# A change to a kernel

A Trainium2 kernel in raw Bass. Each change is traced through the code before it is run; then its result is given, and at the end why.

## The inputs

The reference program's inputs, by name, type and shape:

~~~text
L0_attn_x: float32 [4, 512, 128]
L0_attn_Wq: float32 [128, 128]
L0_attn_bq: float32 [128]
L0_attn_Wk: float32 [128, 128]
L0_attn_bk: float32 [128]
L0_attn_Wv: float32 [128, 128]
L0_attn_bv: float32 [128]
L0_attn_Wl: float32 [128, 128]
L0_attn_bl: float32 [128]
L0_attn_Wo: float32 [128, 128]
L0_attn_bo: float32 [128]
L0_ffn_W_r: float32 [128, 128]
L0_ffn_W_k: float32 [128, 128]
L0_ffn_W_v: float32 [128, 128]
L0_ffn_mu_r: float32 [128]
L0_ffn_mu_k: float32 [128]
~~~

## The kernel

This version passes the check below. Parts that the changes do not touch are left out, as marked.

~~~python
import concourse.bass as bass
from concourse import mybir
from contextlib import ExitStack
def sandwich_kernel(nc, x, Wq, bq, Wk, bk, Wv, bv, Wl, bl, Wo, bo, W_r, W_k, W_v, mu_r, mu_k, out):
    fp32 = mybir.dt.float32
    bf16 = mybir.dt.bfloat16
    u32 = mybir.dt.uint32
    ALU = mybir.AluOpType
    ACT = mybir.ActivationFunctionType
    AX = mybir.AxisListType
    ds = bass.ds
    NB, T, E = x.shape
    H = 16
    D = E // H
    P = 128
    NT = T // P
    GH = 4
    NG = H // GH
    BLK = NG * NT
    LEAD = 6
    PARTS = 3
    ROWS = PARTS * PARTS * D
    KMAX = 96
    KEXP = KMAX + PARTS
    QUAD = 32
    SCALE = float(D) ** -0.5
    EPS = 1e-5
    MINUS_ONES = 0xBF80BF80
    ctx = ExitStack()
    with ctx:
        def sb(name, shape, dt=fp32):
            return ctx.enter_context(nc.sbuf_tensor(name, shape, dt))
        def pb(name, shape, dt=fp32):
            return ctx.enter_context(nc.psum_tensor(name, shape, dt))
        def sem(name):
            return ctx.enter_context(nc.semaphore(name))
        CYC = 2 * PARTS - 1
        q_scr = nc.dram_tensor("q_scr", [NB, CYC, D, H, T], bf16, kind="Internal").ap()
        k_scr = nc.dram_tensor("k_scr", [NB, PARTS, D, H, T], bf16, kind="Internal").ap()
        ident = sb("ident", [P, P])
        ident_b = sb("ident_b", [P, P], bf16)
        w_in = sb("w_in", [P, 9, E])
        WQ, WK, WV, WL, WO, WR, WKF, WVF = range(8)
        w_T = sb("w_T", [P, 5, E])
        T_WK, T_WV, T_WR, T_WKF, T_WVF = range(5)
        w_kl = sb("w_kl", [P, 2, E])
        vec = sb("vec", [P, 8])
        V_BQ, V_BK, V_BV, V_BL, V_MR, V_MK = range(6)
# ... lines 49 to 52 left out
        bout = sb("bout", [P, NT, E])
        neghalf = sb("neghalf", [P, NT])
        eps = sb("eps", [P, NT])
        one = sb("one", [P, 1])
        minus = sb("minus", [P, NT])
        idle = sb("idle", [P, 1])
        x_all = sb("x_all", [P, NB, NT * E])
# ... lines 60 to 68 left out
        kf = sb("kf", [P, T])
# ... lines 70 to 72 left out
        QS = [sb(f"QS{g}", [P, GH, T], bf16) for g in range(NG)]
        KS = [sb(f"KS{g}", [P, GH, T], bf16) for g in range(NG)]
# ... lines 75 to 77 left out
        MC = GH * NT
# ... lines 79 to 81 left out
        o_sb = sb("o_sb", [P, T])
        rsum = sb("rsum", [P, NT, GH])
        oq = sb("oq", [P, NT, H, D])
        oT = sb("oT", [P, T])
        ysb = sb("ysb", [P, NT, E])
        st_y = sb("st_y", [P, NT, 6])
        mv_y = sb("mv_y", [P, NT, 2])
        ve_y = sb("ve_y", [P, NT])
        rs_y = sb("rs_y", [P, NT])
        nm_y = sb("nm_y", [P, NT])
        nb_y = sb("nb_y", [P, NT])
        zy = sb("zy", [P, NT, E])
        x1 = sb("x1", [P, NT, E])
        st_1 = sb("st_1", [P, NT, 6])
        mv_1 = sb("mv_1", [P, NT, 2])
        ve_1 = sb("ve_1", [P, NT])
        rs_1 = sb("rs_1", [P, NT])
        nm_1 = sb("nm_1", [P, NT])
        nb_1 = sb("nb_1", [P, NT])
        x1h = sb("x1h", [P, NT, E])
        xs = sb("xs", [P, 1 + T])
        dx = sb("dx", [P, T])
        xr = sb("xr", [P, T])
        xk = sb("xk", [P, T])
        krelu = sb("krelu", [P, T])
        kact = sb("kact", [P, T])
        er = sb("er", [P, NT * E])
        rr = sb("rr", [P, NT * E])
        f_sb = sb("f_sb", [P, NT, E])
        st_f = sb("st_f", [P, NT, 6])
        mv_f = sb("mv_f", [P, NT, 2])
        ve_f = sb("ve_f", [P, NT])
        rs_f = sb("rs_f", [P, NT])
        nm_f = sb("nm_f", [P, NT])
        nb_f = sb("nb_f", [P, NT])
        zf = sb("zf", [P, NT, E])
        out_sb = sb("out_sb", [P, NT, E])
        psA = pb("psA", [P, 2, 2, T])
        psB = pb("psB", [P, 2, T])
        psO = pb("psO", [P, T])
        psM = pb("psM", [P, T])
# ... lines 123 to 158 left out
        WW = CYC + PARTS
        ld = [sem(f"ld{g}") for g in range(NG)]
        LW = PARTS + 1
# ... lines 162 to 173 left out
        pv_done = sem("pv_done")
        o_tak = sem("o_tak")
        on_rdy = sem("on_rdy")
        o_rec = sem("o_rec")
        on_tak = sem("on_tak")
# ... lines 179 to 181 left out
        y_tak = sem("y_tak")
        y_st = sem("y_st")
        y_ve = sem("y_ve")
        y_rs = sem("y_rs")
        y_nm = sem("y_nm")
        y_nb = sem("y_nb")
        y_z = sem("y_z")
        x1_rdy = sem("x1_rdy")
        x1_st = sem("x1_st")
        x1_ve = sem("x1_ve")
        x1_rs = sem("x1_rs")
        x1_nm = sem("x1_nm")
        x1_nb = sem("x1_nb")
        x1_h = sem("x1_h")
        x1T_rdy = sem("x1T_rdy")
        x1T_tak = sem("x1T_tak")
        d_rdy = sem("d_rdy")
        xk_rdy = sem("xk_rdy")
        xr_rdy = sem("xr_rdy")
        kf_rdy = sem("kf_rdy")
        kf_tak = sem("kf_tak")
        ka_rdy = sem("ka_rdy")
        r_rdy = sem("r_rdy")
        r_tak = sem("r_tak")
        r_add = sem("r_add")
        r_rec = sem("r_rec")
        f_rdy = sem("f_rdy")
        f_tak = sem("f_tak")
        f_st = sem("f_st")
        f_ve = sem("f_ve")
        f_rs = sem("f_rs")
        f_nm = sem("f_nm")
        f_nb = sem("f_nb")
        f_z = sem("f_z")
        out_rdy = sem("out_rdy")
        out_wr = sem("out_wr")
        JOBS = [("F", "on-1", on_tak, NG, 0), ("M", "m1", m_tak, NG, 2), ("F", "oT", oT_tak, 1, 0),
                ("F", "y", y_tak, 1, 0), ("N", "on0", on_tak, NG, 1), ("M", "m2", m_tak, NG, 3),
                ("F", "x1T", x1T_tak, 1, 0), ("N", "on1", on_tak, NG, 2), ("M", "m3", m_tak, NG, 4),
                ("F", "kf", kf_tak, 1, 0), ("F", "r", r_tak, 1, 0), ("F", "f", f_tak, 1, 0),
                ("N", "on2", on_tak, NG, 3), ("L", "m4", m_tak, NG, 5)]
        def job_before(b, job, first, last):
            have = [j for j in JOBS if not (first and j[0] == "F") and not (last and j[0] == "L")]
            at = [j[1] for j in have].index(job)
            if not at:
                return m_tak, b * NG + 1
            _, _, taken, a, c = have[at - 1]
            return taken, b * a + c
        def later(n):
            return not isinstance(n, int) or n > 0
        TAIL = BLK - LEAD
        def score_bank(n, i, last):
            if last and n >= TAIL and i >= 2:
                return psA[:, 0, i - 2, :]
            return psB[:, i % 2, :]
        block = ctx.enter_context(nc.Block())
        @block.sync
        def _(sp):
            def load_x(b):
                sp.dma_start(x_all[:, b, :].rearrange("p (t c) -> p t c", t=NT),
                             x[b, :, :].rearrange("(t p) c -> p t c", p=P)).then_inc(s_xin[b], 16)
            load_x(0)
            for i, w in ((WQ, Wq), (WK, Wk), (WV, Wv), (WL, Wl)):
                sp.dma_start(w_in[:, i, :], w[:, :]).then_inc(s_w[i], 16)
            for i, v in ((V_BQ, bq), (V_BK, bk), (V_BV, bv), (V_BL, bl), (V_MR, mu_r), (V_MK, mu_k)):
                sp.dma_start(vec[:, i:i + 1], v.rearrange("(p a) -> p a", a=1)).then_inc(s_vec, 16)
            sp.dma_start(bo_row[:, :], bo.rearrange("(a n) -> a n", a=1)).then_inc(s_vec, 16)
            def write_parts(b):
                for scr, parts, slots, first, second, third in ((q_scr, qp, CYC, q_tak, q_p1, q_p2),
                                                                (k_scr, kp, PARTS, k_tak, k_p1, k_p2)):
                    for i, (made, count) in enumerate(((first, 2 * b + 2), (second, b + 1), (third, b + 1))):
                        sp.wait_ge(made, count)
                        for slot in range(i, slots, PARTS):
                            sp.dma_start(scr[b, slot, :, :, :].rearrange("d h n -> h d n"),
                                         parts[:, b % 2, i, :]).then_inc(qk_wr[b], 16)
            def load_group(b, g):
# ... lines 258 to 264 left out
                sp.dma_start(KS[g][0:ROWS, :, :].rearrange("p h n -> p (h n)"),
                             k_src.rearrange("a i d h n -> a (i d) (h n)")
                             .broadcast_to([PARTS, PARTS * D, GH * T])).then_inc(ld[g], 16)
            def put_maxima(n, g):
                sp.wait_ge(m_tak, n + 1)
                sp.dma_start(QS[g][KMAX:KEXP, :, :].rearrange("p h n -> p (h n)"),
                             mmT[:, :]).then_inc(m_in, 16)
            def store(b):
                sp.wait_ge(out_rdy, b + 1)
                sp.dma_start(out[ds(b, 1), :, :].rearrange("a (t p) c -> (a p) t c", p=P),
                             out_sb[:, :, :]).then_inc(out_wr, 16)
            for b in range(1, NB):
                load_x(b)
            write_parts(0)
            sp.wait_ge(qk_wr[0], 16 * WW)
            for g in range(NG):
                sp.wait_ge(s_padp, (1, 2, 5, 8)[g])
                if g < 2:
                    sp.wait_ge(s_padv, 2 * g + 2)
                load_group(0, g)
            write_parts(1)
            write_parts(2)
            put_maxima(0, 0)
            write_parts(3)
            for b in range(1, NB):
                sp.wait_ge(qk_wr[b], 16 * WW)
            def batch(b, first, last):
                for g in range(NG):
                    if g < NG - 1 or not last:
                        put_maxima(b * NG + (g + 1), (g + 1) % NG)
                    if not last:
                        sp.wait_ge(b_rdy, b * (BLK * GH) + GH * NT * (g + 1))
                        load_group(b + 1, g)
                if not first:
                    store(b - 1)
            batch(0, True, False)
            with sp.Fori(1, NB - 1) as i:
                batch(i, False, False)
            batch(NB - 1, False, True)
            store(NB - 1)
            sp.wait_ge(out_wr, 16 * NB)
        @block.gpsimd
        def _(pool):
            steps = [0]
            def link(ins):
                steps[0] += 1
                ins.then_inc(s_const, 1)
                pool.wait_ge(s_const, steps[0])
            link(nc.gpsimd.memset(ident[:, :], 0.0))
            link(nc.gpsimd.affine_select(out=ident[:, :], in_=ident[:, :], compare_op=ALU.not_equal,
                                         fill=1.0, base=0, pattern=[[-1, P]], channel_multiplier=1))
            nc.gpsimd.tensor_copy(ident_b[:, :], ident[:, :]).then_inc(s_ident, 1)
            for dst, value in ((neghalf, -0.5), (eps, EPS), (one, 1.0), (minus, -1.0)):
                last = nc.gpsimd.memset(dst[:, :], value)
            link(last)
            def copy(dst, src, free):
                return nc.gpsimd.tensor_tensor(dst, src, one[:, :].broadcast_to([P, free]), ALU.mult)
            def rstd_x(b):
                pool.wait_ge(x_st, (b + 1) * (2 * NT))
                nc.gpsimd.tensor_tensor(ve_x[:, b, :], mv_x[:, b, :, 1], eps[:, :],
                                        ALU.add).then_inc(x_ve, 1)
                pool.wait_ge(x_ve, b + 1)
                nc.gpsimd.tensor_tensor(rs_x[:, b, :], ve_x[:, b, :], neghalf[:, :],
                                        ALU.pow).then_inc(x_rs, 1)
            def scale_and_shift(b, stats, mv, ve, rs, nm, nb, v_sem, r_sem, m_sem, b_sem):
                pool.wait_ge(stats, (b + 1) * (2 * NT))
                nc.gpsimd.tensor_tensor(ve[:, :], mv[:, :, 1], eps[:, :], ALU.add).then_inc(v_sem, 1)
                nc.gpsimd.tensor_tensor(nm[:, :], mv[:, :, 0], minus[:, :], ALU.mult).then_inc(m_sem, 1)
                pool.wait_ge(v_sem, b + 1)
                nc.gpsimd.tensor_tensor(rs[:, :], ve[:, :], neghalf[:, :], ALU.pow).then_inc(r_sem, 1)
                pool.wait_ge(m_sem, b + 1)
                pool.wait_ge(r_sem, b + 1)
                nc.gpsimd.tensor_tensor(nb[:, :], nm[:, :], rs[:, :], ALU.mult).then_inc(b_sem, 1)
            def split_qk(b):
                for full, rest, parts, taken, r1, p2 in ((qf, qr, qp, q_tak, q_r1, q_p2),
                                                         (kf, kr, kp, k_tak, k_r1, k_p2)):
                    pool.wait_ge(taken, b * 2 + 2)
                    pool.wait_ge(p2, b)
                    nc.gpsimd.tensor_tensor(rest[:, :], full[:, :], parts[:, b % 2, 0, :],
                                            ALU.subtract).then_inc(r1, 1)
                for rest, parts, p1, p2 in ((qr, qp, q_p1, q_p2), (kr, kp, k_p1, k_p2)):
                    pool.wait_ge(p1, b + 1)
                    nc.gpsimd.tensor_tensor(parts[:, b % 2, 2, :], rest[:, :], parts[:, b % 2, 1, :],
                                            ALU.subtract).then_inc(p2, 1)
            def v_group(b, g, first):
                if not first:
                    pool.wait_ge(pv_done, b * BLK + (NT * (g + 1) - BLK))
                v = v_st[:, ds(b, 1), :].rearrange("p a (t h d) -> p (a t) h d", t=NT, h=H)
                nc.gpsimd.tensor_tensor(Vg[:, g, :, :, 0:D], v[:, :, GH * g:GH * (g + 1), :],
                                        one[:, :].unsqueeze(2).unsqueeze(3).broadcast_to([P, NT, GH, D]),
                                        ALU.mult).then_inc(vg_rdy, 1)
            pads = [0]
            def pad(ap, value):
                pads[0] += 1
                nc.gpsimd.memset(ap.rearrange("p h n -> p (h n)").bitcast(u32), value)\
                    .then_inc(s_padp, 1)
                pool.wait_ge(s_padp, pads[0])
            def split_maxima(n, g):
                pool.wait_ge(a_max, (n + 1) * (2 * NT))
                if later(n):
                    pool.wait_ge(m_rdy, n)
# ... lines 366 to 387 left out
            split_qk(1)
            pool.wait_ge(v_tak, 1)
            for g in range(NG):
                v_group(0, g, True)
# ... lines 392 to 394 left out
            def batch(b, first, last):
                if not first:
                    v_group(b, NG - 1, False)
                split_maxima(b * NG + 1, 1)
                if not first:
                    scale_and_shift(b - 1, y_st, mv_y, ve_y, rs_y, nm_y, nb_y, y_ve, y_rs, y_nm, y_nb)
                split_maxima(b * NG + 2, 2)
                if not first:
                    add_x(b - 1)
                if not last:
                    v_group(b + 1, 0, False)
                if not first:
                    scale_and_shift(b - 1, x1_st, mv_1, ve_1, rs_1, nm_1, nb_1, x1_ve, x1_rs, x1_nm,
                                    x1_nb)
                    subtract_previous(b - 1)
                if not last:
                    v_group(b + 1, 1, False)
                split_maxima(b * NG + 3, 3)
                if not first:
                    square(b - 1)
                if not last:
                    v_group(b + 1, 2, False)
                    split_maxima(b * NG + 4, 0)
                if not first:
                    finish(b - 1)
            def add_x(e):
                pool.wait_ge(y_z, e + 1)
                nc.gpsimd.tensor_tensor(x1[:, :, :].rearrange("p t c -> p (t c)"),
                                        x_all[:, ds(e, 1), :].rearrange("p a n -> p (a n)"),
                                        zy[:, :, :].rearrange("p t c -> p (t c)"),
                                        ALU.add).then_inc(x1_rdy, 1)
            def subtract_previous(e):
                pool.wait_ge(x1T_tak, e + 1)
                nc.gpsimd.tensor_tensor(dx[:, :], xs[:, 1:1 + T], xs[:, 0:T],
                                        ALU.subtract).then_inc(d_rdy, 1)
            def square(e):
                pool.wait_ge(kf_tak, e + 1)
                nc.gpsimd.tensor_tensor(kact[:, :], krelu[:, :], krelu[:, :],
                                        ALU.mult).then_inc(ka_rdy, 1)
            def finish(e):
                scale_and_shift(e, f_st, mv_f, ve_f, rs_f, nm_f, nb_f, f_ve, f_rs, f_nm, f_nb)
                pool.wait_ge(f_z, e + 1)
                if later(e):
                    pool.wait_ge(out_wr, e * 16)
                nc.gpsimd.tensor_tensor(out_sb[:, :, :], x1[:, :, :], zf[:, :, :],
                                        ALU.add).then_inc(out_rdy, 1)
            batch(0, True, False)
            with pool.Fori(1, NB - 1) as i:
                batch(i, False, False)
            batch(NB - 1, False, True)
            e = NB - 1
            scale_and_shift(e, y_st, mv_y, ve_y, rs_y, nm_y, nb_y, y_ve, y_rs, y_nm, y_nb)
            add_x(e)
            scale_and_shift(e, x1_st, mv_1, ve_1, rs_1, nm_1, nb_1, x1_ve, x1_rs, x1_nm, x1_nb)
            subtract_previous(e)
            square(e)
            finish(e)
        @block.scalar
        def _(act):
            for i, w in ((WO, Wo), (WR, W_r), (WKF, W_k), (WVF, W_v)):
                act.dma_start(w_in[:, i, :], w[:, :]).then_inc(s_w[i], 16)
            act.wait_ge(s_wt, 5)
            nc.scalar.copy(w_T[:, 0:4, :].rearrange("p a n -> p (a n)"), psA[:, 0, 0, :])\
                .then_inc(s_wtc, 1)
            nc.scalar.copy(w_T[:, 4, :], psA[:, 0, 1, 0:E]).then_inc(s_wtc, 1)
            def take_xT(b):
                act.wait_ge(xT_rdy, b + 1)
                if b >= 2:
                    act.wait_ge(v_rdy, b - 1)
                nc.scalar.copy(xhT[:, b % 2, :], psB[:, 0, :]).then_inc(xT_tak, 1)
            def take_parts(b, ps, full, parts, bias, ready, r1, taken):
                act.wait_ge(ready, b + 1)
                if b >= 1:
                    act.wait_ge(r1, b)
                if b >= 2:
                    act.wait_ge(qk_wr[b - 2], 16 * WW)
                nc.scalar.activation(full[:, :], ps[:, :], ACT.Identity, bias=bias).then_inc(taken, 1)
                nc.scalar.activation(parts[:, b % 2, 0, :], ps[:, :], ACT.Identity,
                                     bias=bias).then_inc(taken, 1)
            def take_q(b):
                take_parts(b, psO, qf, qp, vec[:, V_BQ:V_BQ + 1], q_rdy, q_r1, q_tak)
            def take_k(b):
                take_parts(b, psM, kf, kp, b_kl[:, 0:1], k_rdy, k_r1, k_tak)
            def second_part(b, rest, parts, r1, p1):
                act.wait_ge(r1, b + 1)
                nc.scalar.copy(parts[:, b % 2, 1, :], rest[:, :]).then_inc(p1, 1)
            def take_v(b):
                act.wait_ge(v_rdy, b + 1)
                nc.scalar.copy(v_st[:, b, :], psB[:, 1, :]).then_inc(v_tak, 1)
            take_xT(0)
            act.wait_ge(s_wkl, 2)
            nc.scalar.copy(w_kl[:, :, :].rearrange("p a n -> p (a n)"), psA[:, 1, 0, 0:2 * E])\
                .then_inc(s_wklc, 1)
            act.wait_ge(s_vec, 16 * 7)
            take_q(0)
            act.wait_ge(s_bklc, 2)
            take_k(0)
            take_v(0)
# ... lines 493 to 499 left out
            def take_maxima(n):
                act.wait_ge(m_rdy, n + 1)
                if later(n):
                    act.wait_ge(m_in, n * 16)
                nc.scalar.copy(mmT[:, :], psM_b[0:PARTS * MC, 0:P]).then_inc(m_tak, 1)
            def take_o(n):
                act.wait_ge(pv_done, (n + 1) * NT)
                if later(n):
                    act.wait_ge(on_rdy, n)
                nc.scalar.copy(o_sb[:, :], psO[:, :]).then_inc(o_tak, 1)
            def take_oT(e):
                act.wait_ge(oT_rdy, e + 1)
                nc.scalar.copy(oT[:, :], psM[:, :]).then_inc(oT_tak, 1)
            def take_x1T(e):
                act.wait_ge(x1T_rdy, e + 1)
                nc.scalar.copy(xs[:, 1:1 + T], psM[:, :]).then_inc(x1T_tak, 1)
            def take_kf(e):
                act.wait_ge(kf_rdy, e + 1)
                nc.scalar.activation(krelu[:, :], psM[:, :], ACT.Relu).then_inc(kf_tak, 1)
            def take_r(e):
                act.wait_ge(r_rdy, e + 1)
                nc.scalar.activation(er[:, :], psM[:, :], ACT.Exp, scale=-1.0).then_inc(r_tak, 1)
            take_maxima(0)
            def normalise_rows(e, src, dst, rs, nb, shifts, done, before):
                act.wait_ge(shifts, e + 1)
                if before is not None and later(e):
                    act.wait_ge(before, e)
                for t in range(NT):
                    last = nc.scalar.activation(dst[:, t, :], src[:, t, :], ACT.Identity,
                                                scale=rs[:, t:t + 1], bias=nb[:, t:t + 1])
                last.then_inc(done, 1)
            def normalise_y(e):
                normalise_rows(e, ysb, zy, rs_y, nb_y, y_nb, y_z, x1_rdy)
            def normalise_x1(e):
                normalise_rows(e, x1, x1h, rs_1, nb_1, x1_nb, x1_h, None)
            def normalise_f(e):
                normalise_rows(e, f_sb, zf, rs_f, nb_f, f_nb, f_z, out_rdy)
            def exponentials(b, n, i, last):
                act.wait_ge(b_rdy, b * (BLK * GH) + (n * GH + i + 1))
                if n >= 2 or later(b):
                    act.wait_ge(pv_done, b * BLK + (n - 1))
                nc.scalar.activation(pT[:, n % 2, i, :], score_bank(n, i, last), ACT.Exp,
                                     scale=SCALE).then_inc(e_rdy, 1)
            def batch(b, first, last):
                for n in range(BLK):
                    if n % NT == 1 and (n > 1 or not first):
                        take_o(b * NG + (n // NT - 1))
                    if n % NT == 3 and (n < 15 or not last):
                        take_maxima(b * NG + (n // NT + 1))
                    if n == 6 and not first:
                        normalise_y(b - 1)
                    if n == 8 and not first:
                        normalise_x1(b - 1)
                    if n == 9 and not first:
                        take_x1T(b - 1)
                    if n == 12 and not first:
                        take_r(b - 1)
                    exponentials(b, n, 0, last)
                    exponentials(b, n, 1, last)
                    if n == 3 and not first:
                        take_oT(b - 1)
                    if n == 11 and not first:
                        take_kf(b - 1)
                    exponentials(b, n, 2, last)
                    exponentials(b, n, 3, last)
                if not first:
                    normalise_f(b - 1)
            batch(0, True, False)
            with act.Fori(1, NB - 1) as i:
                batch(i, False, False)
            batch(NB - 1, False, True)
            take_o(NB * NG - 1)
            take_oT(NB - 1)
            normalise_y(NB - 1)
            normalise_x1(NB - 1)
            take_x1T(NB - 1)
            take_kf(NB - 1)
            take_r(NB - 1)
            normalise_f(NB - 1)
        @block.vector
        def _(dve):
            def stats(src, st, mv, s):
                for t in range(NT):
                    nc.vector.bn_stats(st[:, t, :], src(t)).then_inc(s[0], 1)
                dve.wait_ge(s[0], s[1] * (2 * NT) + NT)
                nc.vector.memset(idle[:, :], 0.0)
                for t in range(NT):
                    nc.vector.bn_aggr(mv[:, t, :], st[:, t, :]).then_inc(s[0], 1)
            def x_stats(b):
                dve.wait_ge(s_xin[b], 16)
                stats(lambda t: x_all[:, b, E * t:E * (t + 1)], st_x[:, b, :, :], mv_x[:, b, :, :], (x_st, b))
            def x_normalise(b):
                dve.wait_ge(x_rs, b + 1)
                for t in range(NT):
                    last = nc.vector.tensor_scalar(xh[:, b, t, :], x_all[:, b, E * t:E * (t + 1)],
                                                   mv_x[:, b, t, 0:1], rs_x[:, b, t:t + 1],
                                                   ALU.subtract, ALU.mult)
                last.then_inc(x_h, 1)
            def split_first(full, rest, parts, taken, r1, p1, p2):
                dve.wait_ge(taken, 2)
                nc.vector.tensor_tensor(rest[:, :], full[:, :], parts[:, 0, 0, :],
                                        ALU.subtract).then_inc(r1, 1)
                dve.wait_ge(r1, 1)
                nc.vector.tensor_copy(parts[:, 0, 1, :], rest[:, :]).then_inc(p1, 1)
                dve.wait_ge(p1, 1)
                nc.vector.tensor_tensor(parts[:, 0, 2, :], rest[:, :], parts[:, 0, 1, :],
                                        ALU.subtract).then_inc(p2, 1)
            def pad(ap, value):
                nc.vector.memset(ap.rearrange("p h n -> p (h n)").bitcast(u32), value)\
                    .then_inc(s_padv, 1)
# ... lines 610 to 612 left out
            pad(KS[0][KMAX:KEXP, :, :], MINUS_ONES)
            dve.wait_ge(s_vec, 16 * 7)
            dve.wait_ge(s_bkl, 2)
            nc.vector.tensor_tensor(b_kl[:, 0:1], psA[:, 1, 1, 0:1], vec[:, V_BL:V_BL + 1],
                                    ALU.add).then_inc(s_bklc, 1)
            nc.vector.tensor_tensor(b_kl[:, 1:2], psA[:, 1, 1, 1:2], vec[:, V_BL:V_BL + 1],
                                    ALU.add).then_inc(s_bklc, 1)
            split_first(qf, qr, qp, q_tak, q_r1, q_p1, q_p2)
            dve.wait_ge(s_bklc, 2)
            nc.vector.tensor_copy(bvl_wide[:, :], b_kl[:, 1:2].broadcast_to([P, P])).then_inc(s_wide, 1)
            split_first(kf, kr, kp, k_tak, k_r1, k_p1, k_p2)
            x_stats(1)
# ... lines 625 to 630 left out
            x_normalise(3)
            dve.wait_ge(s_bo, 1)
            for t in range(NT):
                last = nc.vector.tensor_copy(bout[:, t, :], psA[:, 1, 1, 0:E])
            last.then_inc(s_boc, 1)
            def maxima(group, a, g, h, u, free):
                dve.wait_ge(a_rdy, a * 2 + (u + 1))
                if h == 0 and u == 0 and free:
                    dve.wait_ge(m_p2, group - 1)
                c = NT * h + 2 * u
                nc.vector.tensor_reduce(out=mx[:, g % 2, c:c + 2], in_=psA[:, u, :, :],
                                        axis=AX.X, op=ALU.max).then_inc(a_max, 1)
            def normalise(b, g, wait_oq):
                n = b * NG + g
                dve.wait_ge(on_rdy, n + 1)
                o = psM[:, :].rearrange("p (t h c) -> p t h c", t=NT, h=GH)
                nc.vector.reciprocal(rsum[:, :, :], o[:, :, :, D]).then_inc(o_rec, 1)
                dve.wait_ge(o_rec, n + 1)
                if wait_oq:
                    dve.wait_ge(oT_rdy, b)
                nc.vector.tensor_tensor(oq[:, :, GH * g:GH * (g + 1), :], o[:, :, :, 0:D],
                                        rsum[:, :, :].unsqueeze(3).broadcast_to([P, NT, GH, D]),
                                        ALU.mult).then_inc(on_tak, 1)
# ... lines 654 to 656 left out
            def take_y(e):
                dve.wait_ge(y_rdy, e + 1)
                nc.vector.tensor_tensor(ysb[:, :, :].rearrange("p t c -> p (t c)"), psM[:, :],
                                        bout[:, :, :].rearrange("p t c -> p (t c)"),
                                        ALU.add).then_inc(y_tak, 1)
                dve.wait_ge(y_tak, e + 1)
            def y_stats(e):
                stats(lambda t: ysb[:, t, :], st_y, mv_y, (y_st, e))
            def x1_stats(e):
                dve.wait_ge(x1_rdy, e + 1)
                stats(lambda t: x1[:, t, :], st_1, mv_1, (x1_st, e))
            def mix(e, dst, mu, s):
                dve.wait_ge(d_rdy, e + 1)
                nc.vector.scalar_tensor_tensor(out=dst[:, :], in0=dx[:, :], scalar=vec[:, mu:mu + 1],
                                               in1=xs[:, 0:T], op0=ALU.mult, op1=ALU.add).then_inc(s, 1)
            def sigmoid_sum(e):
                dve.wait_ge(r_tak, e + 1)
                nc.vector.tensor_scalar(rr[:, :], er[:, :], 1.0, None, ALU.add).then_inc(r_add, 1)
                dve.wait_ge(r_add, e + 1)
            def take_f(e):
                dve.wait_ge(f_rdy, e + 1)
                dve.wait_ge(r_rec, (e + 1) * NT)
                nc.vector.tensor_tensor(f_sb[:, :, :].rearrange("p t c -> p (t c)"), psM[:, :],
                                        er[:, :], ALU.mult).then_inc(f_tak, 1)
                dve.wait_ge(f_tak, e + 1)
            def f_stats(e):
                stats(lambda t: f_sb[:, t, :], st_f, mv_f, (f_st, e))
            def sigmoid_part(e, t):
                nc.vector.reciprocal(er[:, E * t:E * (t + 1)], rr[:, E * t:E * (t + 1)])\
                    .then_inc(r_rec, 1)
            def batch(b, first, last):
                for n in range(BLK):
                    ahead = n + LEAD
                    g, h = ahead // GH % NG, ahead % GH
                    if n == 2 and not first:
                        normalise(b - 1, NG - 1, False)
                    if n == 4 and not first:
                        take_y(b - 1)
                    if n in (6, 10):
                        normalise(b, n // NT - 1, n == 6 and not first)
                    if n == 14:
                        if not first:
                            take_f(b - 1)
                        normalise(b, 2, False)
                    if ahead < BLK or not last:
                        maxima(b * NG + ahead // GH, b * BLK + ahead, g, h, 0, ahead >= 2 * GH or not first)
                    if n == 12 and not first:
                        sigmoid_sum(b - 1)
                        sigmoid_part(b - 1, 0)
                    if n == 13 and not first:
                        sigmoid_part(b - 1, 2)
                    if ahead < BLK or not last:
                        maxima(b * NG + ahead // GH, b * BLK + ahead, g, h, 1, False)
                    if n == 4 and not first:
                        y_stats(b - 1)
                    if n == 6 and not first:
                        x1_stats(b - 1)
                    if n == 10 and not first:
                        mix(b - 1, xk, V_MK, xk_rdy)
                        mix(b - 1, xr, V_MR, xr_rdy)
                    if n == 12 and not first:
                        sigmoid_part(b - 1, 1)
                    if n == 13 and not first:
                        sigmoid_part(b - 1, 3)
                    if n == 14 and not first:
                        f_stats(b - 1)
            batch(0, True, False)
            with dve.Fori(1, NB - 1) as i:
                batch(i, False, False)
            batch(NB - 1, False, True)
            e = NB - 1
            normalise(e, NG - 1, False)
            take_y(e)
            y_stats(e)
            x1_stats(e)
            mix(e, xk, V_MK, xk_rdy)
            mix(e, xr, V_MR, xr_rdy)
            sigmoid_sum(e)
            for t in range(NT):
                sigmoid_part(e, t)
            take_f(e)
            f_stats(e)
        @block.tensor
        def _(pe):
            pe.wait_ge(s_ident, 1)
            for j, i in ((T_WK, WK), (T_WV, WV), (T_WR, WR), (T_WKF, WKF), (T_WVF, WVF)):
                pe.wait_ge(s_w[i], 16)
                nc.tensor.transpose(psA[:, 0, j // 4, E * (j % 4):E * (j % 4 + 1)], w_in[:, i, :],
                                    ident[:, :]).then_inc(s_wt, 1)
            def product_by_tile(lhs, rhs, ready):
                for t in range(NT):
                    last = nc.tensor.matmul(psM[:, E * t:E * (t + 1)], lhs[:, P * t:P * (t + 1)], rhs,
                                            start=True, stop=True)
                last.then_inc(ready, 1)
            def transposes(src, ready):
                for t in range(NT):
                    last = nc.tensor.transpose(psM[:, P * t:P * (t + 1)], src(t), ident[:, :])
                last.then_inc(ready, 1)
            def job_xT(e):
                pe.wait_ge(x_h, e + 1)
                for t in range(NT):
                    last = nc.tensor.transpose(psB[:, 0, P * t:P * (t + 1)], xh[:, e, t, :], ident[:, :])
                last.then_inc(xT_rdy, 1)
            def job_q(e):
                pe.wait_ge(xT_tak, e + 1)
                if e:
                    pe.wait_ge(q_tak, 2 * e)
                nc.tensor.matmul(psO[:, :], w_in[:, WQ, :], xhT[:, e % 2, :], start=True, stop=True)\
                    .then_inc(q_rdy, 1)
            def job_k(e):
                if e:
                    pe.wait_ge(k_tak, 2 * e)
                nc.tensor.matmul(psM[:, :], w_kl[:, 0, :], xhT[:, e % 2, :], start=True, stop=True)\
                    .then_inc(k_rdy, 1)
            def job_v(e):
                if e:
                    pe.wait_ge(v_tak, e)
                for t in range(NT):
                    last = nc.tensor.matmul(psB[:, 1, E * t:E * (t + 1)], xhT[:, e % 2, P * t:P * (t + 1)],
                                            w_kl[:, 1, :], start=True, stop=True)
                last.then_inc(v_rdy, 1)
            def job_m(n):
                pe.wait_ge(m_p2, n + 1)
                nc.tensor.transpose(psM_b[:, 0:P], mm[:, :], ident_b[:, :]).then_inc(m_rdy, 1)
            def job_on(n):
                pe.wait_ge(o_tak, n + 1)
                transposes(lambda t: o_sb[:, P * t:P * (t + 1)], on_rdy)
            def job_oT(e):
                pe.wait_ge(on_tak, (e + 1) * NG)
                transposes(lambda t: oq[:, t, :, :].rearrange("p h d -> p (h d)"), oT_rdy)
            def job_y(e):
                pe.wait_ge(oT_tak, e + 1)
                product_by_tile(oT, w_in[:, WO, :], y_rdy)
            def job_x1T(e):
                pe.wait_ge(x1_h, e + 1)
                transposes(lambda t: x1h[:, t, :], x1T_rdy)
            def job_kf(e):
                pe.wait_ge(xk_rdy, e + 1)
                nc.tensor.matmul(psM[:, :], w_T[:, T_WKF, :], xk[:, :], start=True, stop=True)\
                    .then_inc(kf_rdy, 1)
            def job_r(e):
                pe.wait_ge(xr_rdy, e + 1)
                product_by_tile(xr, w_T[:, T_WR, :], r_rdy)
            def job_f(e):
                pe.wait_ge(ka_rdy, e + 1)
                product_by_tile(kact, w_T[:, T_WVF, :], f_rdy)
# ... lines 803 to 826 left out
            def times_v(b, n, later_group):
                g, t = n // NT % NG, n % NT
                if t == 0:
                    pe.wait_ge(vg_rdy, b * NG + (n // NT + 1))
                    if later_group:
                        pe.wait_ge(o_tak, b * NG + n // NT)
                pe.wait_ge(e_rdy, b * (BLK * GH) + GH * (n + 1))
                for i in range(GH):
                    last = nc.tensor.matmul(psO[QUAD * i:QUAD * (i + 1), :], Vg[:, g, t, i, :],
                                            pT[:, n % 2, i, :], start=(t == 0), stop=(t == NT - 1))
                last.then_inc(pv_done, 1)
# ... lines 838 to 877 left out
            def batch(b, first, last):
                def job(name, do):
                    pe.wait_ge(*job_before(b, name, first, last))
                    do()
                for n in range(BLK):
                    scores_for_exponentials(b, n, 0, n > 0 or not first, last)
                    scores_for_exponentials(b, n, 1, n > 0 or not first, last)
                    if n == 3 and not first:
                        job("oT", lambda: job_oT(b - 1))
                    if n == 11 and not first:
                        job("kf", lambda: job_kf(b - 1))
                    if n == 14:
                        job("on2", lambda: job_on(b * NG + 2))
                    ahead = n + LEAD
                    if ahead < BLK or not last:
                        for u in range(2):
                            scores_for_maxima(b + ahead // BLK, b * BLK + ahead, ahead // GH % NG,
                                              ahead % GH, u, True)
                    scores_for_exponentials(b, n, 2, True, last)
                    scores_for_exponentials(b, n, 3, True, last)
                    if n or not first:
                        times_v_before(b, n, first)
                    if n == 1 and not first:
                        job("on-1", lambda: job_on(b * NG - 1))
                    if n in (2, 6, 10):
                        job(f"m{n // NT + 1}", lambda: job_m(b * NG + (n // NT + 1)))
                    if n == 3 and not first:
                        job("y", lambda: job_y(b - 1))
                    if n in (5, 9):
                        job(f"on{n // NT - 1}", lambda: job_on(b * NG + (n // NT - 1)))
                    if n == 8 and not first:
                        job("x1T", lambda: job_x1T(b - 1))
                    if n == 11 and not first:
                        job("r", lambda: job_r(b - 1))
                    if n == 13 and not first:
                        job("f", lambda: job_f(b - 1))
                    if n == 14 and not last:
                        job("m4", lambda: job_m(b * NG + NG))
            def times_v_before(b, n, first):
                if n:
                    times_v(b, n - 1, n > 1 or not first)
                else:
                    times_v(b - 1, BLK - 1, True)
            batch(0, True, False)
            with pe.Fori(1, NB - 1) as i:
                batch(i, False, False)
            batch(NB - 1, False, True)
            e = NB - 1
            times_v(e, BLK - 1, True)
            pe.wait_ge(on_tak, NG * e + 3)
            job_on(NG * e + 3)
            job_oT(e)
            job_y(e)
            pe.wait_ge(y_tak, e + 1)
            job_x1T(e)
            job_kf(e)
            pe.wait_ge(kf_tak, e + 1)
            job_r(e)
            pe.wait_ge(r_tak, e + 1)
            job_f(e)
_INS = ["x", "Wq", "bq", "Wk", "bk", "Wv", "bv", "Wl", "bl", "Wo", "bo"]
_FFN = ["W_r", "W_k", "W_v", "mu_r", "mu_k"]
def kernel(**inputs):
    import numpy as _np
    import concourse.bacc as _bacc
    from concourse import mybir as _mybir
    from concourse.bass_utils import run_bass_kernel_spmd as _run
    nc = _bacc.Bacc("TRN2", target_bir_lowering=False, num_devices=1)
    arrays, args = {}, []
    for name in ["L0_attn_" + n for n in _INS] + ["L0_ffn_" + n for n in _FFN]:
        a = _np.ascontiguousarray(inputs[name])
        arrays[f"in_{name}_dram"] = a
        args.append(nc.dram_tensor(f"in_{name}_dram", a.shape, _mybir.dt.from_np(a.dtype),
                                   kind="ExternalInput").ap())
    shape = inputs["L0_attn_x"].shape
    args.append(nc.dram_tensor("out_dram", shape, _mybir.dt.float32, kind="ExternalOutput").ap())
    sandwich_kernel(nc, *args)
    r = _run(nc, [arrays], core_ids=[0])
    return r.results[0]["out_dram"]
~~~

## The check

Each version is built for the chip and then run in the instruction-level simulator with its race detector on. The run must end, and the outputs must be finite and agree with the reference within bounds. A version can fail by a data race, a semaphore race, a deadlock, NaN or inf, wrong values, a read of memory that it has not written, or a refusal by the build. The simulator fills memory that was never written with NaN and refuses most reads of bytes that still belong to an earlier tile.

## Change 1, to the kernel above

~~~diff
--- before.py
+++ after.py
@@ -215,6 +215,51 @@
         f_z = sem("f_z")
         out_rdy = sem("out_rdy")
         out_wr = sem("out_wr")
+        HALF = NT // 2
+        z_o = sem("z_o")
+        z_on = sem("z_on")
+        z_rec = sem("z_rec")
+        z_oq = sem("z_oq")
+        z_oT = sem("z_oT")
+        z_oTc = sem("z_oTc")
+        z_yp = sem("z_yp")
+        z_y = sem("z_y")
+        z_yst = sem("z_yst")
+        z_yve = sem("z_yve")
+        z_yrs = sem("z_yrs")
+        z_yc = sem("z_yc")
+        z_x1 = sem("z_x1")
+        z_1st = sem("z_1st")
+        z_1ve = sem("z_1ve")
+        z_1rs = sem("z_1rs")
+        z_1h = sem("z_1h")
+        z_xT = sem("z_xT")
+        z_xs = sem("z_xs")
+        z_d = sem("z_d")
+        z_xr = sem("z_xr")
+        z_xk = sem("z_xk")
+        z_r = sem("z_r")
+        z_kf = sem("z_kf")
+        z_er = sem("z_er")
+        z_add = sem("z_add")
+        z_relu = sem("z_relu")
+        z_ka = sem("z_ka")
+        z_gate = sem("z_gate")
+        z_fp = sem("z_fp")
+        z_f = sem("z_f")
+        z_fst = sem("z_fst")
+        z_fve = sem("z_fve")
+        z_frs = sem("z_frs")
+        z_fc = sem("z_fc")
+        z_out = sem("z_out")
+        z_wr = sem("z_wr")
+        z_bank = {"on": (psA[:, 0, 0, :], psA[:, 0, 1, :]), "oT": (psA[:, 1, 0, :], psA[:, 1, 1, :]),
+                  "y": (psB[:, 0, :], psB[:, 1, :]), "x1T": (psM[:, :], psO[:, :])}
+        z_bank.update({"r": z_bank["on"], "kf": z_bank["oT"], "f": z_bank["y"]})
+        def z_cols(u):
+            return slice(HALF * P * u, HALF * P * (u + 1))
+        def z_tiles(u):
+            return range(HALF * u, HALF * (u + 1))
         JOBS = [("F", "on-1", on_tak, NG, 0), ("M", "m1", m_tak, NG, 2), ("F", "oT", oT_tak, 1, 0),
                 ("F", "y", y_tak, 1, 0), ("N", "on0", on_tak, NG, 1), ("M", "m2", m_tak, NG, 3),
                 ("F", "x1T", x1T_tak, 1, 0), ("N", "on1", on_tak, NG, 2), ("M", "m3", m_tak, NG, 4),
@@ -301,8 +346,12 @@
             with sp.Fori(1, NB - 1) as i:
                 batch(i, False, False)
             batch(NB - 1, False, True)
-            store(NB - 1)
-            sp.wait_ge(out_wr, 16 * NB)
+            for u in range(2):
+                sp.wait_ge(z_out, u + 1)
+                sp.dma_start(out[NB - 1, z_cols(u), :].rearrange("(t p) c -> p t c", p=P),
+                             out_sb[:, HALF * u:HALF * (u + 1), :]).then_inc(z_wr, 16)
+            sp.wait_ge(out_wr, 16 * (NB - 1))
+            sp.wait_ge(z_wr, 16 * 2)
         @block.gpsimd
         def _(pool):
             steps = [0]
@@ -442,13 +491,22 @@
             with pool.Fori(1, NB - 1) as i:
                 batch(i, False, False)
             batch(NB - 1, False, True)
-            e = NB - 1
-            scale_and_shift(e, y_st, mv_y, ve_y, rs_y, nm_y, nb_y, y_ve, y_rs, y_nm, y_nb)
-            add_x(e)
-            scale_and_shift(e, x1_st, mv_1, ve_1, rs_1, nm_1, nb_1, x1_ve, x1_rs, x1_nm, x1_nb)
-            subtract_previous(e)
-            square(e)
-            finish(e)
+            def z_rstd(u, stats, mv, ve, rs, v_sem, r_sem):
+                h = slice(HALF * u, HALF * (u + 1))
+                pool.wait_ge(stats, 2 * HALF * (u + 1))
+                nc.gpsimd.tensor_tensor(ve[:, h], mv[:, h, 1], eps[:, h], ALU.add).then_inc(v_sem, 1)
+                pool.wait_ge(v_sem, u + 1)
+                nc.gpsimd.tensor_tensor(rs[:, h], ve[:, h], neghalf[:, h], ALU.pow).then_inc(r_sem, 1)
+            for u in range(2):
+                z_rstd(u, z_yst, mv_y, ve_y, rs_y, z_yve, z_yrs)
+            for u in range(2):
+                z_rstd(u, z_1st, mv_1, ve_1, rs_1, z_1ve, z_1rs)
+            for u in range(2):
+                pool.wait_ge(z_relu, u + 1)
+                nc.gpsimd.tensor_tensor(kact[:, z_cols(u)], krelu[:, z_cols(u)], krelu[:, z_cols(u)],
+                                        ALU.mult).then_inc(z_ka, 1)
+            for u in range(2):
+                z_rstd(u, z_fst, mv_f, ve_f, rs_f, z_fve, z_frs)
         @block.scalar
         def _(act):
             for i, w in ((WO, Wo), (WR, W_r), (WKF, W_k), (WVF, W_v)):
@@ -568,14 +626,23 @@
             with act.Fori(1, NB - 1) as i:
                 batch(i, False, False)
             batch(NB - 1, False, True)
-            take_o(NB * NG - 1)
-            take_oT(NB - 1)
-            normalise_y(NB - 1)
-            normalise_x1(NB - 1)
-            take_x1T(NB - 1)
-            take_kf(NB - 1)
-            take_r(NB - 1)
-            normalise_f(NB - 1)
+            for u in range(2):
+                act.wait_ge(z_oT, u + 1)
+                nc.scalar.copy(oT[:, z_cols(u)], z_bank["oT"][u][:, z_cols(u)]).then_inc(z_oTc, 1)
+            for u in range(2):
+                act.wait_ge(z_xT, u + 1)
+                nc.scalar.copy(xs[:, 1 + HALF * P * u:1 + HALF * P * (u + 1)],
+                               z_bank["x1T"][u][:, z_cols(u)]).then_inc(z_xs, 1)
+            for u in range(2):
+                act.wait_ge(z_r, u + 1)
+                nc.scalar.activation(er[:, z_cols(u)], z_bank["r"][u][:, z_cols(u)], ACT.Exp,
+                                     scale=-1.0).then_inc(z_er, 1)
+                act.wait_ge(z_er, u + 1)
+                nc.scalar.activation(rr[:, z_cols(u)], er[:, z_cols(u)], ACT.Identity,
+                                     bias=one[:, :]).then_inc(z_add, 1)
+                act.wait_ge(z_kf, u + 1)
+                nc.scalar.activation(krelu[:, z_cols(u)], z_bank["kf"][u][:, z_cols(u)],
+                                     ACT.Relu).then_inc(z_relu, 1)
         @block.vector
         def _(dve):
             def stats(src, st, mv, s):
@@ -725,17 +792,100 @@
                 batch(i, False, False)
             batch(NB - 1, False, True)
             e = NB - 1
-            normalise(e, NG - 1, False)
-            take_y(e)
-            y_stats(e)
-            x1_stats(e)
-            mix(e, xk, V_MK, xk_rdy)
-            mix(e, xr, V_MR, xr_rdy)
-            sigmoid_sum(e)
-            for t in range(NT):
-                sigmoid_part(e, t)
-            take_f(e)
-            f_stats(e)
+            def z_normalise(u):
+                dve.wait_ge(z_on, u + 1)
+                h = slice(HALF * u, HALF * (u + 1))
+                o = z_bank["on"][u][:, z_cols(u)].rearrange("p (t h c) -> p t h c", t=HALF, h=GH)
+                nc.vector.reciprocal(rsum[:, h, :], o[:, :, :, D]).then_inc(z_rec, 1)
+                dve.wait_ge(z_rec, u + 1)
+                nc.vector.tensor_tensor(oq[:, h, GH * (NG - 1):H, :], o[:, :, :, 0:D],
+                                        rsum[:, h, :].unsqueeze(3).broadcast_to([P, HALF, GH, D]),
+                                        ALU.mult).then_inc(z_oq, 1)
+            def z_stats(u, src, st, mv, s):
+                for t in z_tiles(u):
+                    nc.vector.bn_stats(st[:, t, :], src[:, t, :]).then_inc(s, 1)
+                dve.wait_ge(s, 2 * HALF * u + HALF)
+                for t in z_tiles(u):
+                    nc.vector.bn_aggr(mv[:, t, :], st[:, t, :]).then_inc(s, 1)
+            def z_take_y(u):
+                dve.wait_ge(z_yp, u + 1)
+                h = slice(HALF * u, HALF * (u + 1))
+                nc.vector.tensor_tensor(ysb[:, h, :].rearrange("p t c -> p (t c)"),
+                                        z_bank["y"][u][:, z_cols(u)],
+                                        bout[:, h, :].rearrange("p t c -> p (t c)"),
+                                        ALU.add).then_inc(z_y, 1)
+                dve.wait_ge(z_y, u + 1)
+                z_stats(u, ysb, st_y, mv_y, z_yst)
+            def z_centre(u, src, dst, mv, stats, done):
+                dve.wait_ge(stats, 2 * HALF * (u + 1))
+                for t in z_tiles(u):
+                    last = nc.vector.tensor_scalar(dst[:, t, :], src[:, t, :], mv[:, t, 0:1], None,
+                                                   ALU.subtract)
+                last.then_inc(done, 1)
+            def z_scale_add(u, src, rs, other, dst, centred, scales, done):
+                dve.wait_ge(centred, u + 1)
+                dve.wait_ge(scales, u + 1)
+                for t in z_tiles(u):
+                    last = nc.vector.scalar_tensor_tensor(out=dst[:, t, :], in0=src[:, t, :],
+                                                          scalar=rs[:, t:t + 1], in1=other(t),
+                                                          op0=ALU.mult, op1=ALU.add)
+                last.then_inc(done, 1)
+            def z_take_x1(u):
+                z_scale_add(u, zy, rs_y, lambda t: x_all[:, e, E * t:E * (t + 1)], x1, z_yc, z_yrs, z_x1)
+                dve.wait_ge(z_x1, u + 1)
+                z_stats(u, x1, st_1, mv_1, z_1st)
+            def z_normalise_x1(u):
+                dve.wait_ge(z_1rs, u + 1)
+                for t in z_tiles(u):
+                    last = nc.vector.tensor_scalar(x1h[:, t, :], x1[:, t, :], mv_1[:, t, 0:1],
+                                                   rs_1[:, t:t + 1], ALU.subtract, ALU.mult)
+                last.then_inc(z_1h, 1)
+            def z_mix(u):
+                dve.wait_ge(z_xs, u + 1)
+                now = slice(1 + HALF * P * u, 1 + HALF * P * (u + 1))
+                nc.vector.tensor_tensor(dx[:, z_cols(u)], xs[:, now], xs[:, z_cols(u)],
+                                        ALU.subtract).then_inc(z_d, 1)
+                dve.wait_ge(z_d, u + 1)
+                for dst, mu, s in ((xr, V_MR, z_xr), (xk, V_MK, z_xk)):
+                    nc.vector.scalar_tensor_tensor(out=dst[:, z_cols(u)], in0=dx[:, z_cols(u)],
+                                                   scalar=vec[:, mu:mu + 1], in1=xs[:, z_cols(u)],
+                                                   op0=ALU.mult, op1=ALU.add).then_inc(s, 1)
+            def z_take_gate(u):
+                dve.wait_ge(z_add, u + 1)
+                nc.vector.reciprocal(er[:, z_cols(u)], rr[:, z_cols(u)]).then_inc(z_gate, 1)
+            def z_take_f(u):
+                dve.wait_ge(z_fp, u + 1)
+                dve.wait_ge(z_gate, u + 1)
+                h = slice(HALF * u, HALF * (u + 1))
+                nc.vector.tensor_tensor(f_sb[:, h, :].rearrange("p t c -> p (t c)"),
+                                        z_bank["f"][u][:, z_cols(u)], er[:, z_cols(u)],
+                                        ALU.mult).then_inc(z_f, 1)
+                dve.wait_ge(z_f, u + 1)
+                z_stats(u, f_sb, st_f, mv_f, z_fst)
+            dve.wait_ge(pv_done, NB * BLK)
+            for u in range(2):
+                nc.vector.tensor_copy(o_sb[:, z_cols(u)], psO[:, z_cols(u)]).then_inc(z_o, 1)
+            z_normalise(0)
+            z_normalise(1)
+            z_take_y(0)
+            z_centre(0, ysb, zy, mv_y, z_yst, z_yc)
+            z_take_y(1)
+            z_take_x1(0)
+            z_centre(1, ysb, zy, mv_y, z_yst, z_yc)
+            z_take_x1(1)
+            z_normalise_x1(0)
+            z_mix(0)
+            z_normalise_x1(1)
+            z_mix(1)
+            z_take_gate(0)
+            z_take_gate(1)
+            z_take_f(0)
+            z_centre(0, f_sb, zf, mv_f, z_fst, z_fc)
+            z_take_f(1)
+            dve.wait_ge(out_wr, 16 * (NB - 1))
+            z_scale_add(0, zf, rs_f, lambda t: x1[:, t, :], out_sb, z_fc, z_frs, z_out)
+            z_centre(1, f_sb, zf, mv_f, z_fst, z_fc)
+            z_scale_add(1, zf, rs_f, lambda t: x1[:, t, :], out_sb, z_fc, z_frs, z_out)
         @block.tensor
         def _(pe):
             pe.wait_ge(s_ident, 1)
@@ -924,17 +1074,36 @@
             batch(NB - 1, False, True)
             e = NB - 1
             times_v(e, BLK - 1, True)
-            pe.wait_ge(on_tak, NG * e + 3)
-            job_on(NG * e + 3)
-            job_oT(e)
-            job_y(e)
-            pe.wait_ge(y_tak, e + 1)
-            job_x1T(e)
-            job_kf(e)
-            pe.wait_ge(kf_tak, e + 1)
-            job_r(e)
-            pe.wait_ge(r_tak, e + 1)
-            job_f(e)
+            def z_transposes(u, bank, src, ready):
+                for t in z_tiles(u):
+                    last = nc.tensor.transpose(z_bank[bank][u][:, P * t:P * (t + 1)], src(t), ident[:, :])
+                last.then_inc(ready, 1)
+            def z_product_by_tile(u, bank, lhs, rhs, ready):
+                for t in z_tiles(u):
+                    last = nc.tensor.matmul(z_bank[bank][u][:, E * t:E * (t + 1)],
+                                            lhs[:, P * t:P * (t + 1)], rhs, start=True, stop=True)
+                last.then_inc(ready, 1)
+            for u in range(2):
+                pe.wait_ge(z_o, u + 1)
+                z_transposes(u, "on", lambda t: o_sb[:, P * t:P * (t + 1)], z_on)
+            for u in range(2):
+                pe.wait_ge(z_oq, u + 1)
+                z_transposes(u, "oT", lambda t: oq[:, t, :, :].rearrange("p h d -> p (h d)"), z_oT)
+            for u in range(2):
+                pe.wait_ge(z_oTc, u + 1)
+                z_product_by_tile(u, "y", oT, w_in[:, WO, :], z_yp)
+            for u in range(2):
+                pe.wait_ge(z_1h, u + 1)
+                z_transposes(u, "x1T", lambda t: x1h[:, t, :], z_xT)
+            for u in range(2):
+                pe.wait_ge(z_xr, u + 1)
+                z_product_by_tile(u, "r", xr, w_T[:, T_WR, :], z_r)
+                pe.wait_ge(z_xk, u + 1)
+                nc.tensor.matmul(z_bank["kf"][u][:, z_cols(u)], w_T[:, T_WKF, :], xk[:, z_cols(u)],
+                                 start=True, stop=True).then_inc(z_kf, 1)
+            for u in range(2):
+                pe.wait_ge(z_ka, u + 1)
+                z_product_by_tile(u, "f", kact, w_T[:, T_WVF, :], z_fp)
 _INS = ["x", "Wq", "bq", "Wk", "bk", "Wv", "bv", "Wl", "bl", "Wo", "bo"]
 _FFN = ["W_r", "W_k", "W_v", "mu_r", "mu_k"]
 def kernel(**inputs):
~~~

### Trace

1. Inventory, in diff order.
 - Setup: HALF=2, 37 `z_` semaphores, `z_bank` views over psA (4 banks), psB (2), psM and psO, plus `z_cols` and `z_tiles`. No new tensor.
 - sync: the last store becomes two half stores on `z_out`/`z_wr`.
 - gpsimd: the tail becomes `z_rstd` for y, x1 and f, and the square by halves.
 - scalar: the tail copies oT and xs, then er, rr and krelu by halves.
 - vector: the tail takes o_sb, oq, ysb, zy, x1, x1h, dx, xr, xk, gate, f_sb, zf and out_sb.
 - tensor: the tail writes the `z_bank` banks by halves.

2. Sizes. `z_cols(0)` is 0:256 and `z_cols(1)` is 256:512, with T=512 and P=E=128. Each `psA[:, a, b, :]` is 512 fp32, one 2 KiB bank, so the eight views cover eight distinct banks. The printed semaphore lines, the arrays `s_w` and `s_xin`, and room for the omitted lines come to somewhere over a hundred. Adding 37 stays under the 256 on the core, of which some are reserved, given by the Trainium skill's architecture page.

3. Start of the tail. Vector runs `dve.wait_ge(pv_done, NB * BLK)`, one increment per `times_v`, 16 per batch, so the last is exactly NB*16. Does overwriting o_sb hit a reader? Its last reader is `job_on(4e+2)` at n=14 on TensorE, before the final `times_v`; matmuls complete in program order. `take_o` for that group was seen through `on_rdy` in `normalise(b, 2)`. psO is read by vector only, and no printed scalar line reads it after `take_o` is removed. TensorE next writes psO for x1T half 1, after `z_1h` >= 2.

4. "on" banks, `psA[:, 0, 0/1, :]`. In the last batch `score_bank` puts scores here for n >= 10. Could an exponential still be reading? `times_v(e, 15)` waits for the full e_rdy, so all Exp reads are finished. Maxima reads precede the z_o copies on the vector queue, which is strict FIFO. The same two facts free `psA[:, 1, ...]` and psB. The body of `scores_for_exponentials` is omitted; it runs earlier on the same TensorE queue.

5. z_normalise(0): z_on>=1, o view c=256/(2*4)=32, D=8, so column 8 is the row sum. reciprocal, then a wait on z_rec=1, then the multiply into `oq[:, 0:2, 12:16, :]`. Groups 0 to 2 of oq were written by earlier vector instructions whose on_tak TensorE's tail no longer awaits. Trip u=1 waits for 2 and uses tiles 2 and 3. TensorE meanwhile reads tiles 0 and 1 only, from a different bank than vector reads.

6. oT and y. Scalar copies the halves of psA[:,1,0] and psA[:,1,1]; job_y(e-1) read oT earlier on TensorE, before z_oT. y goes to psB after z_oTc. `z_take_y(0)`: z_y=1, then two bn_stats, a wait for 2, and two aggr giving z_yst=4. u=1: stats reach 6, wait 2*2*1+2=6, aggr reach 8. The `idle` memset is gone; is aggr then reading st too soon? The semaphore wait on all completed bn_stats remains, and it supplies the read-after-write order. Pool waits are 4 and 8, matching.

7. Is x1 overwritten while Pool's `finish(e-1)` still reads x1? No vector wait on `out_rdy` exists. But `z_scale_add(0)` first does `wait_ge(z_yrs, 1)`, and that increment comes from a Pool instruction after finish(e-1). Each Q7 core takes its own partitions in order and completion joins all eight, so every core's share of finish is done. This also frees zf, f_sb (finish waited f_z) and mv_f.

8. Vector/Pool order for deadlock. Vector: take_y(0), centre(0), take_y(1), take_x1(0). Pool does both y halves first, and the second needs z_yst=8, produced by take_y(1) before take_x1(0) blocks. take_x1(0) yields z_1st=4 and take_x1(1) yields 8. normalise_x1(0) needs z_1rs=1, available by then. mix(0) needs z_xs=1, from x1T half 0 alone, so x1h half 1 coming later creates no cycle.

9. xs shift. Half 0 writes columns 1..256, half 1 257..512. mix(0) reads 0..256 and mix(1) reads 256..512, with z_xs 1 and 2. Scalar's half 1 write does not touch the columns of mix(0). Column 0 belongs to earlier, omitted setup, unchanged here. The old x1h reader, job_x1T(e-1), reached vector through x1T_tak and d_rdy. Pool wrote dx before, and `mix(e-1)` waited for that.

10. FFN half. TensorE order r0, kf0, r1, kf1. "r" reuses the "on" banks, whose reads by z_normalise preceded z_xr. "kf" reuses the "oT" banks, already read before z_oTc. Scalar: er, wait z_er, rr = er + one, then Relu. `one` is [P,1], a legal bias, written by Pool long before and ordered through the chain. Vector overwrites er only after z_add, which the er reader itself increments. Pool squares after z_relu; krelu's former reader square(e-1) precedes z_yrs, on which z_kf depends.

11. f into psB: z_ka arrives long after z_take_y read psB, and TensorE passed z_1h. take_f(0) has z_fp=1 and z_gate=2. z_fst runs to 4, then 8; Pool `z_rstd` matches. rs_f's old reader normalise_f(e-1) was awaited through f_z. rs_1's old reader `normalise_x1(e-1)` precedes x1T_tak, which Pool awaited. rs_y's was awaited by add_x through y_z.

12. Output. `dve.wait_ge(out_wr, 16 * (NB - 1))`: sync's last batch does `store(NB-2)`, so the total is 16*(NB-1) and out_sb is free. z_out 1 and 2 gate stores of rows 0:256 and 256:512 with t=2, matching out_sb tiles 0:2 and 2:4. The final waits cover both semaphores. Vector writes half 1 while the DMA reads half 0, disjoint bytes.

13. Arithmetic: (y - mean)*rstd + x equals the old y*rstd - mean*rstd + x. The gate is 1/(1+exp(-r)) as before. `tensor_scalar` with a [P,1] subtract and None follows an accepted form. Each two-input vector instruction has at most one PSUM input, and Pool operands are all SBUF.

14. Weighing: no fault was found. The riskiest access is the vector write of x1 against Pool's finish(e-1), closed by `dve.wait_ge(scales, u + 1)` on z_yrs. The remaining risk sits in omitted lines and in builder rules on the new slices. The forecast is a pass.

Verdict before the run: it passes the check (chance of passing: 88 in 100).

### Result

The version passed the check.

## Why change 1 passed

A near version failed with a data race:

~~~text
PsumBankConflict: PSUM bank conflict (core 0): Activation READ(psO) and the earlier DVE READ(psO) both use PSUM bank 6, partitions 0-31, and nothing orders them: the earlier instruction is DVE instruction #336 and engine Activation is only synchronized with DVE instructions through #335.
Prior Instruction I-2290 : DVE TensorCopy wait:S[pv_done]>=64 out=[dt.float32@o_sb_set:[[512, 128], [1, 256]]] in=[dt.float32@psO_set:[[512, 128], [1, 256]]]  update:S[z_o]++1
Current Instruction I-1672 : ACT TensorCopy wait:S[on_rdy]>=15 out=[dt.float32@o_sb_set+256:[[512, 128], [1, 256]]] in=[dt.float32@psO_set+256:[[512, 128], [1, 256]]]  update:S[z_o]++1
~~~

From that version to this one (the hunks that bear on the fault; 4 others are left out):

~~~diff
--- before.py
+++ after.py
@@ -254,6 +254,7 @@
         z_out = sem("z_out")
         z_wr = sem("z_wr")
-        z_bank = {"on": psA[:, 0, 0, :], "oT": psA[:, 0, 1, :], "y": psA[:, 1, 0, :],
-                  "x1T": psA[:, 1, 1, :], "r": psB[:, 0, :], "kf": psB[:, 1, :], "f": psM[:, :]}
+        z_bank = {"on": (psA[:, 0, 0, :], psA[:, 0, 1, :]), "oT": (psA[:, 1, 0, :], psA[:, 1, 1, :]),
+                  "y": (psB[:, 0, :], psB[:, 1, :]), "x1T": (psM[:, :], psO[:, :])}
+        z_bank.update({"r": z_bank["on"], "kf": z_bank["oT"], "f": z_bank["y"]})
         def z_cols(u):
             return slice(HALF * P * u, HALF * P * (u + 1))
@@ -626,17 +627,14 @@
                 batch(i, False, False)
             batch(NB - 1, False, True)
-            act.wait_ge(pv_done, NB * BLK)
-            act.wait_ge(on_rdy, NB * NG - 1)
-            nc.scalar.copy(o_sb[:, z_cols(1)], psO[:, z_cols(1)]).then_inc(z_o, 1)
             for u in range(2):
                 act.wait_ge(z_oT, u + 1)
-                nc.scalar.copy(oT[:, z_cols(u)], z_bank["oT"][:, z_cols(u)]).then_inc(z_oTc, 1)
+                nc.scalar.copy(oT[:, z_cols(u)], z_bank["oT"][u][:, z_cols(u)]).then_inc(z_oTc, 1)
             for u in range(2):
                 act.wait_ge(z_xT, u + 1)
                 nc.scalar.copy(xs[:, 1 + HALF * P * u:1 + HALF * P * (u + 1)],
-                               z_bank["x1T"][:, z_cols(u)]).then_inc(z_xs, 1)
+                               z_bank["x1T"][u][:, z_cols(u)]).then_inc(z_xs, 1)
             for u in range(2):
                 act.wait_ge(z_r, u + 1)
-                nc.scalar.activation(er[:, z_cols(u)], z_bank["r"][:, z_cols(u)], ACT.Exp,
+                nc.scalar.activation(er[:, z_cols(u)], z_bank["r"][u][:, z_cols(u)], ACT.Exp,
                                      scale=-1.0).then_inc(z_er, 1)
                 act.wait_ge(z_er, u + 1)
@@ -861,10 +859,11 @@
                 h = slice(HALF * u, HALF * (u + 1))
                 nc.vector.tensor_tensor(f_sb[:, h, :].rearrange("p t c -> p (t c)"),
-                                        z_bank["f"][:, z_cols(u)], er[:, z_cols(u)],
+                                        z_bank["f"][u][:, z_cols(u)], er[:, z_cols(u)],
                                         ALU.mult).then_inc(z_f, 1)
                 dve.wait_ge(z_f, u + 1)
                 z_stats(u, f_sb, st_f, mv_f, z_fst)
             dve.wait_ge(pv_done, NB * BLK)
-            nc.vector.tensor_copy(o_sb[:, z_cols(0)], psO[:, z_cols(0)]).then_inc(z_o, 1)
+            for u in range(2):
+                nc.vector.tensor_copy(o_sb[:, z_cols(u)], psO[:, z_cols(u)]).then_inc(z_o, 1)
             z_normalise(0)
             z_normalise(1)
@@ -1078,13 +1077,13 @@
             def z_transposes(u, bank, src, ready):
                 for t in z_tiles(u):
-                    last = nc.tensor.transpose(z_bank[bank][:, P * t:P * (t + 1)], src(t), ident[:, :])
+                    last = nc.tensor.transpose(z_bank[bank][u][:, P * t:P * (t + 1)], src(t), ident[:, :])
                 last.then_inc(ready, 1)
             def z_product_by_tile(u, bank, lhs, rhs, ready):
                 for t in z_tiles(u):
-                    last = nc.tensor.matmul(z_bank[bank][:, E * t:E * (t + 1)],
+                    last = nc.tensor.matmul(z_bank[bank][u][:, E * t:E * (t + 1)],
                                             lhs[:, P * t:P * (t + 1)], rhs, start=True, stop=True)
                 last.then_inc(ready, 1)
-            pe.wait_ge(z_o, 2)
-            for u in range(2):
+            for u in range(2):
+                pe.wait_ge(z_o, u + 1)
                 z_transposes(u, "on", lambda t: o_sb[:, P * t:P * (t + 1)], z_on)
             for u in range(2):
~~~

The easiest place to break is the tail's read of psO into `o_sb`. The bank may be read by two engines only if something orders them. The near version gave `o_sb` half 0 to vector and half 1 to scalar, through `psO[:, z_cols(0)]` and `psO[:, z_cols(1)]`, with no order between the two copies. The columns are disjoint, but both lie in one bank. The message names this pair: ACT I-1672 against DVE I-2290, bank 6, partitions 0-31.

Here both copies stand in `for u in range(2): nc.vector.tensor_copy(o_sb[:, z_cols(u)], psO[:, z_cols(u)])`, behind `dve.wait_ge(pv_done, NB * BLK)`. One engine makes both of these reads, after the last `times_v`; scalar reads psO again only for x1T half 1, ordered through `z_o`, `z_1h` and `z_xT`. The rule comes from the message and from the Trainium skill's PSUM page, where ScalarE and VectorE reads of one bank and quadrant collide whatever the columns.

The near version's `z_bank` also put both halves of each product in one bank. There, TensorE could write half 1 while another engine read half 0. That is likely a further conflict (not run on its own). The pairs such as `(psA[:, 0, 0, :], psA[:, 0, 1, :])` remove it, and reuse for "r", "kf" and "f" follows waits on the earlier readers.

On a chip. No chip run of this version is shown, and a pass in the simulator leaves that open.

The trace in hindsight. The forecast was right. Steps 2 and 3 decide it: eight distinct banks, and vector making both o_sb copies from psO after `pv_done`.

Step 3 is false in "psO is read by vector only, and no printed scalar line reads it": `take_o` still reads psO inside scalar's `batch`, and the tail's xs copy reads `z_bank["x1T"][1]`, which is psO. Both are ordered against vector's copies, the first through `o_tak` and `pv_done`, the second through `z_o`, `z_1h` and `z_xT`.

Step 5 is false in "reads tiles 0 and 1 only, from a different bank": TensorE reads those tiles from `oq` in SBUF and writes `psA[:, 1, 0, :]`, while vector reads `psA[:, 0, 1, :]`.

Step 11 is loose in "take_f(0) has z_fp=1 and z_gate=2": its wait is `z_gate` at 1, since u is 0, though both gate instructions stand before it on the vector queue.

Step 14 ranked the x1 overwrite first; the near run shows the bank sharing was the live risk. Step 13 left the pointer `tensor_scalar` with None on "an accepted form"; the pass settles that the build takes it. Steps 4 and 9 lean on left-out lines.

To carry over. When a tail is split into halves over several engines, list for each PSUM bank which engines touch either half and what orders them. Disjoint columns of one bank do not separate two engines, even when both only read.
